# A change to a kernel

A Trainium2 kernel in raw Bass. Each change is traced through the code before it is run; then its result is given, and at the end why.

## The inputs

The reference program's inputs, by name, type and shape:

~~~text
x: float32 [8, 512, 512]
ctx_1024: float32 [8, 512, 512]
mask_BxSxS2_fk0: float32 [8, 512, 512]
L0_xattn_weights: float32 [512, 512]
L0_xattn_bias: float32 [512]
L0_ffn_weight_q: int8 [512, 512]
L0_ffn_weight_scale: float32 [512]
L0_ffn_bias: float32 [512]
~~~

## The kernel

This version passes the check below. Parts that the changes do not touch are left out, as marked.

~~~python
from contextlib import ExitStack
import concourse.bass as bass
from concourse import mybir
F32 = mybir.dt.float32
F32R = mybir.dt.float32r
BF16 = mybir.dt.bfloat16
I8 = mybir.dt.int8
I32 = mybir.dt.int32
ALU = mybir.AluOpType
ACT = mybir.ActivationFunctionType
AX_X = mybir.AxisListType.X
P = 128
D = 512
NT = D // P
BATCHES = 8
ROWS = 512
TILES = BATCHES * ROWS // P
PER_BATCH = ROWS // P
SCORE_DIV = 0.72
LN_EPS = 1e-5
QUANT_EPS = 1e-6
QMAX = 127.0
ROUND_MAGIC = 1.5 * 2.0 ** 23
BODY = 2 * PER_BATCH
PHASE = PER_BATCH
HEAD = -PER_BATCH
LOOP_FIRST = PER_BATCH
LOOPS = (TILES - 2 * PER_BATCH) // BODY
TAIL = LOOP_FIRST + LOOPS * BODY
TAIL_STEPS = PER_BATCH + 2
FILLS = 7
WARM_UPS = 7
LAST_WARM_UPS = 5
LAST = TILES - 1
HALF = D // 2
def exists(base, n):
    return not isinstance(base, int) or 0 <= base + n < TILES
def last_batch(base):
    return isinstance(base, int) and base == TAIL
def slot(n, ring):
    return (PHASE + n) % ring
def wait_count(eng, sem, base, n):
    if isinstance(base, int):
        if base + n > 0:
            eng.wait_ge(sem, base + n)
    else:
        assert LOOP_FIRST + n > 0
        eng.wait_ge(sem, base + n)
def wait_dma(eng, sems, base, n):
    ring = len(sems)
    uses = (PHASE + n) // ring + 1
    eng.wait_ge(sems[slot(n, ring)], base * (16 // ring) + (16 * uses - PHASE * (16 // ring)))
def run_steps(eng, step, tail_steps=TAIL_STEPS):
    for d in range(PER_BATCH, BODY):
        step(HEAD, d)
    with eng.Fori(0, LOOPS) as pair:
        base = eng.snap(pair * BODY + LOOP_FIRST)
        for d in range(BODY):
            step(base, d)
    for d in range(tail_steps):
        step(TAIL, d)
def xattn_ffn_kernel(nc, x, ctx_rows, mask, weights, attn_bias, weight_q, weight_scale, ffn_bias, out):
    x_rows = x.rearrange("b s d -> (b s) d")
    ctx_flat = ctx_rows.rearrange("b s d -> (b s) d")
    mask_rows = mask.rearrange("b q k -> (b q) k")
    out_rows = out.rearrange("b s d -> (b s) d")
    with ExitStack() as stack:
        def sb(name, shape, dt=F32):
            return stack.enter_context(nc.sbuf_tensor(name, shape, dt))
        def bank(name):
            return stack.enter_context(nc.psum_tensor(name, [P, D], F32))
        def sem(name):
            return stack.enter_context(nc.semaphore(name))
        def sems(name, n):
            return [sem(f"{name}{i}") for i in range(n)]
        identity = sb("identity", [P, P])
# ... lines 77 to 83 left out
        w_raw = sb("w_raw", [P, NT, D])
        w_hi = sb("w_hi", [P, NT, D], F32R)
        w_lo = sb("w_lo", [P, NT, D], F32R)
        attn_bias_col = sb("attn_bias_col", [P, NT])
# ... lines 88 to 92 left out
        wq_rows = sb("wq_rows", [P, NT, D], BF16)
        wq_t = sb("wq_t", [P, NT, D], BF16)
        wscale_wide = sb("wscale_wide", [P, D])
        ffn_bias_wide = sb("ffn_bias_wide", [P, D])
        x_in = sb("x_in", [P, 8, D])
        ctx_in = sb("ctx_in", [P, 4, D])
        mask_in = sb("mask_in", [P, 4, D])
        x_norm = sb("x_norm", [P, 2, D])
        xt_hi = sb("xt_hi", [P, 2, NT, P], F32R)
        xt_lo = sb("xt_lo", [P, 2, NT, P], F32R)
        x_plus = sb("x_plus", [P, 2, D])
        probs = sb("probs", [P, 2, D])
        pt_hi = sb("pt_hi", [P, 2, NT, P], F32R)
# ... lines 106 to 114 left out
        ct_hi = sb("ct_hi", [P, 2, NT, ROWS], F32R)
        ct_lo = sb("ct_lo", [P, 2, NT, ROWS], F32R)
# ... lines 117 to 131 left out
        abs_max = sb("abs_max", [P, 4])
        q_range = sb("q_range", [P, 4])
        inv_range = sb("inv_range", [P, 4])
        x_scale = sb("x_scale", [P, 4])
        neg_gain = sb("neg_gain", [P, 4])
        last_stats2 = sb("last_stats2", [P, 2, 6])
        last_x1_plus = sb("last_x1_plus", [P, D])
        last_out = sb("last_out", [P, D])
        ps_scores = bank("ps_scores")
        ps_xt = bank("ps_xt")
        ps_ct = bank("ps_ct")
        ps_vw = bank("ps_vw")
        ps_pt = bank("ps_pt")
        ps_attn = bank("ps_attn")
        ps_ut = bank("ps_ut")
        ps_ffn = bank("ps_ffn")
        first_ct_banks = [ps_ct, ps_vw, ps_pt, ps_attn]
        first_vw_banks = [ps_vw, ps_attn, ps_ut, ps_ffn]
        last_attn_banks = [ps_attn, ps_vw]
        last_ffn_banks = [ps_ct, ps_xt]
        x_loaded = sems("x_loaded", 8)
        ctx_loaded = sems("ctx_loaded", 4)
        mask_loaded = sems("mask_loaded", 4)
        out_stored = sems("out_stored", 2)
        last_stored = sem("last_stored")
        w_loaded = sems("w_loaded", NT)
        attn_bias_loaded = sem("attn_bias_loaded")
        wq_loaded = sem("wq_loaded")
        wscale_loaded = sem("wscale_loaded")
        ffn_bias_loaded = sem("ffn_bias_loaded")
        fills_done = sem("fills_done")
        ones_ready = sem("ones_ready")
# ... lines 164 to 171 left out
        bias_w_ready = sem("bias_w_ready")
        wq_rows_ready = sem("wq_rows_ready")
        wq_t_done = sem("wq_t_done")
        wq_t_ready = sem("wq_t_ready")
        scores_done = sem("scores_done")
        xt_done = sem("xt_done")
        ct_done = sem("ct_done")
        vw_done = sem("vw_done")
        pt_done = sem("pt_done")
        attn_done = sem("attn_done")
        ut_done = sem("ut_done")
        ffn_done = sem("ffn_done")
        stats1_ready = sem("stats1_ready")
# ... lines 185 to 192 left out
        ct_hi_ready = sem("ct_hi_ready")
        ct_lo_ready = sem("ct_lo_ready")
# ... lines 195 to 227 left out
        last_out_ready = sem("last_out_ready")
        def col(tile, n):
            k = slot(n, 4)
            return tile[:, k:k + 1]
        def batch_of(n):
            return slot(n, BODY) // PER_BATCH
        def is_tile(base, n, tile):
            return isinstance(base, int) and base + n == tile
        def ffn_bank(base, n):
            return ps_scores if is_tile(base, n, LAST - 1) else ps_ffn
        def half_of(h):
            return slice(h * HALF, (h + 1) * HALF)
        def flat(ap):
            return ap.rearrange("p t d -> p (t d)")
        block = stack.enter_context(nc.Block())
        @block.sync
        def _(sp):
            def load_x(tile, k):
                sp.dma_start(x_in[:, k, :], x_rows[bass.ds(tile, P), :]).then_inc(x_loaded[k], 16)
            def load_ctx(tile, k):
                sp.dma_start(ctx_in[:, k, :], ctx_flat[bass.ds(tile, P), :]).then_inc(ctx_loaded[k], 16)
            def load_mask(tile, k):
                sp.dma_start(mask_in[:, k, :], mask_rows[bass.ds(tile, P), :]).then_inc(mask_loaded[k], 16)
            load_x(0, 0)
            for t in range(PER_BATCH):
                load_ctx(t * P, t)
            for t in range(NT):
                sp.dma_start(w_raw[:, t, :], weights[t * P:(t + 1) * P, :]).then_inc(w_loaded[t], 16)
            load_x(1 * P, 1)
            sp.wait_ge(ct_done, 1)
            load_ctx(PER_BATCH * P, 0)
            load_mask(0, 0)
            load_x(2 * P, 2)
            with nc.allow_non_contiguous_dma(reason="512 bias values, one per partition and chunk"):
                sp.dma_start(attn_bias_col[:, :], attn_bias.rearrange("(t p) -> p t", p=P)) \
                    .then_inc(attn_bias_loaded, 16)
            sp.dma_start(wq_words[:, :, :], weight_q.rearrange("(t p) i -> p t i", p=P)).then_inc(wq_loaded, 16)
            load_x(3 * P, 3)
            load_mask(1 * P, 1)
            def load_ffn_constants():
                sp.dma_start(ffn_bias_wide[:, :], ffn_bias.rearrange("(a d) -> a d", a=1).to_broadcast([P, D])) \
                    .then_inc(ffn_bias_loaded, 16)
                sp.dma_start(wscale_wide[:, :], weight_scale.rearrange("(a d) -> a d", a=1).to_broadcast([P, D])) \
                    .then_inc(wscale_loaded, 16)
            def step(base, d, row):
                n = d + 4
                if exists(base, n):
                    wait_count(sp, x_norm_ready, base, n - 8 + 1)
                    wait_count(sp, x_plus_ready, base, n - 8 + 1)
                    load_x(row + n * P, slot(n, 8))
                if exists(base, n) and not is_tile(base, n, PER_BATCH):
                    wait_count(sp, ct_done, base, n - 4 + 1)
                    load_ctx(row + n * P, slot(n, 4))
                n = d + 2
                if exists(base, n):
                    wait_count(sp, probs_ready, base, n - 4 + 1)
                    load_mask(row + n * P, slot(n, 4))
                if is_tile(base, d, 0):
                    load_ffn_constants()
                n = d - 4
                if is_tile(base, n, LAST):
                    for h in range(2):
                        sp.wait_ge(last_out_ready, h + 2)
                        sp.dma_start(out_rows[LAST * P:TILES * P, half_of(h)], last_out[:, half_of(h)]) \
                            .then_inc(last_stored, 16)
                elif exists(base, n):
                    if is_tile(base, n, LAST - 1):
                        sp.wait_ge(last_out_ready, 1)
                    else:
                        wait_count(sp, out_ready, base, n + 1)
                    k = slot(n, 2)
                    sp.dma_start(out_rows[bass.ds(row + n * P, P), :], out_tile[:, k, :]) \
                        .then_inc(out_stored[k], 16)
# ... lines 301 to 309 left out
            sp.wait_ge(out_stored[0], 16 * (TILES // 2))
            sp.wait_ge(out_stored[1], 16 * (TILES // 2 - 1))
            sp.wait_ge(last_stored, 2 * 16)
        @block.tensor
        def _(pe):
            def warm_up(bank_, products):
                for _ in range(products):
                    nc.tensor.matmul(bank_[:, 0:P], ones[:, :], ones[:, :], start=True, stop=True)
            def transpose4(bank_, src, done, eye=identity):
                for t in range(NT):
                    last = nc.tensor.transpose(bank_[:, t * P:(t + 1) * P], src[:, t * P:(t + 1) * P], eye[:, :])
                last.then_inc(done, 1)
            def product3(bank_, lhs_hi, lhs_lo, rhs_hi, rhs_lo, done, before=None):
                for t in range(NT):
                    if before:
                        before(t)
                    nc.tensor.matmul(bank_, lhs_hi(t), rhs_hi(t), start=(t == 0), stop=False)
                    nc.tensor.matmul(bank_, lhs_hi(t), rhs_lo(t), start=False, stop=False)
                    last = nc.tensor.matmul(bank_, lhs_lo(t), rhs_hi(t), start=False, stop=(t == NT - 1))
                last.then_inc(done, 1)
            def first_scores():
                for h in range(2):
                    def pass_(lhs, rhs, first=False, last=False):
                        for t in range(NT):
                            product = nc.tensor.matmul(ps_scores[:, half_of(h)], lhs[:, 0, t, :],
                                                       rhs[:, 0, t, half_of(h)], start=(first and t == 0),
                                                       stop=(last and t == NT - 1))
                        return product
                    pe.wait_ge(xt_hi_ready, 1)
                    pe.wait_ge(ct_hi_ready, (h + 1) * PER_BATCH // 2)
                    pass_(xt_hi, ct_hi, first=True)
                    pe.wait_ge(xt_lo_ready, 1)
                    pass_(xt_lo, ct_hi)
                    pe.wait_ge(ct_lo_ready, (h + 1) * PER_BATCH // 2)
                    done = pass_(xt_hi, ct_lo, last=True)
                done.then_inc(scores_done, 1)
            def ctx_times_w(base, n, bank_):
                j = slot(n, PER_BATCH)
                half = batch_of(n)
                product3(bank_[:, :], lambda t: ct_hi[:, half, t, j * P:(j + 1) * P],
                         lambda t: ct_lo[:, half, t, j * P:(j + 1) * P],
                         lambda t: w_hi[:, t, :], lambda t: w_lo[:, t, :], vw_done,
                         before=(lambda t: pe.wait_ge(w_lo_ready, t + 1)) if is_tile(base, n, 0) else None)
            def bias_times_w():
                pe.wait_ge(bias_lo_ready, 1)
                pe.wait_ge(vw_lo_ready, 2)
                product3(ps_attn[:, :], lambda t: attn_bias_hi[:, t, :], lambda t: attn_bias_lo[:, t, :],
                         lambda t: w_hi[:, t, :], lambda t: w_lo[:, t, :], bias_w_done)
            def turn_ffn_weights():
                pe.wait_ge(identity16_ready, 1)
                pe.wait_ge(wq_rows_ready, 1)
                for i in range(NT):
                    into = (ps_ut, ps_ffn)[i // 2][:, :].bitcast(BF16)
                    for o in range(NT):
                        at = (i % 2) * D + o * P
                        last = nc.tensor.transpose(into[:, at:at + P], wq_rows[:, o, i * P:(i + 1) * P],
                                                   identity16[:, :])
                    if i % 2:
                        last.then_inc(wq_t_done, 1)
            pe.wait_ge(ones_ready, 1)
            warm_up(ps_ffn, WARM_UPS)
            pe.wait_ge(identity_ready, 1)
            for t in range(PER_BATCH):
                if t == PER_BATCH - 1:
                    pe.wait_ge(x_norm_ready, 1)
                    transpose4(ps_xt, x_norm[:, 0, :], xt_done)
                pe.wait_ge(ctx_loaded[t], 16)
                transpose4(first_ct_banks[t], ctx_in[:, t, :], ct_done)
            def step(base, d):
                if is_tile(base, d, 0):
                    first_scores()
                    for t in range(2):
                        ctx_times_w(base, d + t, first_vw_banks[t])
                elif exists(base, d):
# ... lines 384 to 386 left out
                    if slot(d, PER_BATCH) == 0:
                        wait_count(pe, ct_lo_ready, base, d + PER_BATCH)
                    wait_count(pe, probs_ready, base, d)
                    product3(ps_scores[:, :], lambda t: xt_hi[:, k, t, :], lambda t: xt_lo[:, k, t, :],
                             lambda t: ct_hi[:, half, t, :], lambda t: ct_lo[:, half, t, :], scores_done)
                if exists(base, d + 1):
                    n = d + 1
                    wait_count(pe, x_norm_ready, base, n + 1)
                    wait_count(pe, xt_lo_ready, base, n)
                    transpose4(ps_xt, x_norm[:, slot(n, 2), :], xt_done)
                if exists(base, d + 4):
                    n = d + 4
                    wait_dma(pe, ctx_loaded, base, n)
                    wait_count(pe, ct_lo_ready, base, n)
                    transpose4(ps_ct, ctx_in[:, slot(n, 4), :], ct_done)
                def turn_integers(n):
                    if is_tile(base, n, LAST):
                        pe.wait_ge(last_x1_int_ready, 1)
                    else:
                        wait_count(pe, x1_int_ready, base, n + 1)
                    wait_count(pe, xq_t_ready, base, n)
                    if is_tile(base, n, 0):
                        pe.wait_ge(wq_t_ready, 2)
                    transpose4(ps_ut[:, :].bitcast(BF16), x1_int[:, slot(n, 2), :], ut_done, identity16)
# ... lines 411 to 443 left out
                def turn_probs(n):
                    wait_count(pe, probs_ready, base, n + 1)
                    wait_count(pe, pt_lo_ready, base, n)
                    transpose4(ps_pt, probs[:, slot(n, 2), :], pt_done)
# ... lines 448 to 473 left out
                if exists(base, d + 4):
                    n = d + 4
                    wait_count(pe, ct_lo_ready, base, n + 1)
                    wait_count(pe, vw_lo_ready, base, n if not is_tile(base, n, PER_BATCH) else d + 1)
                    ctx_times_w(base, n, ps_vw)
                if is_tile(base, d, 1):
                    turn_ffn_weights()
            run_steps(pe, step)
        @block.scalar
        def _(act):
            def split_ctx(n, bank_):
                j = slot(n, PER_BATCH)
                nc.scalar.activation(ct_hi[:, batch_of(n), :, j * P:(j + 1) * P],
                                     bank_[:, :].rearrange("p (t k) -> p t k", t=NT),
                                     ACT.Copy).then_inc(ct_hi_ready, 1)
            def normalise(base, n):
                wait_count(act, shift1_ready, base, n + 1)
                wait_count(act, xt_done, base, n - 1)
                nc.scalar.activation(x_norm[:, slot(n, 2), :], x_in[:, slot(n, 8), :], ACT.Identity,
                                     bias=col(shift1, n), scale=col(rstd1, n)).then_inc(x_norm_ready, 1)
            def split_x(base, n):
                wait_count(act, xt_done, base, n + 1)
                nc.scalar.activation(flat(xt_hi[:, slot(n, 2), :, :]), ps_xt[:, :], ACT.Copy).then_inc(xt_hi_ready, 1)
            def split_vw(base, n, bank_):
                wait_count(act, vw_done, base, n + 1)
                nc.scalar.activation(vw_hi[:, batch_of(n), slot(n, PER_BATCH), :], bank_[:, :],
                                     ACT.Copy).then_inc(vw_hi_ready, 1)
            for t in range(PER_BATCH):
                if t == 1:
                    normalise(HEAD, PER_BATCH)
                if t == PER_BATCH // 2:
                    split_x(HEAD, PER_BATCH)
                act.wait_ge(ct_done, t + 1)
                split_ctx(PER_BATCH + t, first_ct_banks[t])
            for t in range(NT):
                act.wait_ge(w_loaded[t], 16)
                nc.scalar.activation(w_hi[:, t, :], w_raw[:, t, :], ACT.Copy).then_inc(w_hi_ready, 1)
            normalise(HEAD, PER_BATCH + 1)
            def step(base, d):
                def clear_integers(n):
                    wait_count(act, ut_done, base, n + 1)
                    wait_count(act, ffn_done, base, n - 1)
                    nc.scalar.activation(flat(xq_t[:, slot(n, 2), :, :]), ps_ut[:, :].bitcast(BF16)[:, 0:D],
                                         ACT.Copy).then_inc(xq_t_ready, 1)
                def round_integers(n):
                    wait_count(act, neg_gain_ready, base, n + 1)
                    nc.scalar.activation(x1_round[:, slot(n, 2), :], x1_neg[:, slot(n, 2), :], ACT.Identity,
                                         bias=round_magic[:, 0:1], scale=col(neg_gain, n)).then_inc(x1_round_ready, 1)
                    wait_count(act, x1_round_ready, base, n + 1)
                    wait_count(act, ut_done, base, n - 1)
                    nc.scalar.activation(x1_int[:, slot(n, 2), :], x1_round[:, slot(n, 2), :], ACT.Copy,
                                         bias=-ROUND_MAGIC).then_inc(x1_int_ready, 1)
                if exists(base, d):
                    wait_count(act, neg_max_ready, base, d + 1)
                    nc.scalar.activation(ps_scores[:, :], ps_scores[:, :], ACT.Exp, bias=col(neg_max, d),
                                         scale=1.0, accum_out=col(prob_sum, d)).then_inc(exp_ready, 1)
                if exists(base, d + 1):
                    split_x(base, d + 1)
                if exists(base, d + 4):
                    wait_count(act, ct_done, base, d + 5)
                    split_ctx(d + 4, ps_ct)
                if last_batch(base) and d > 0 and not is_tile(base, d - 2, LAST):
                    round_integers(d - 2)
                late = last_batch(base) and exists(base, d)
                if exists(base, d - 2) and not late:
                    clear_integers(d - 2)
                if exists(base, d + 2):
                    normalise(base, d + 2)
                if is_tile(base, d, 0):
                    for t in range(2):
                        split_vw(base, d + t, first_vw_banks[t])
                    act.wait_ge(bias_wide_ready, NT)
                    nc.scalar.activation(attn_bias_hi[:, :, :], attn_bias_wide[:, :, :],
                                         ACT.Copy).then_inc(bias_hi_ready, 1)
                if exists(base, d):
                    wait_count(act, pt_done, base, d + 1)
                    nc.scalar.activation(flat(pt_hi[:, slot(d, 2), :, :]), ps_pt[:, :],
                                         ACT.Copy).then_inc(pt_hi_ready, 1)
                if late:
                    clear_integers(d - 2)
                if is_tile(base, d, 0):
                    for t in range(2, PER_BATCH):
                        split_vw(base, d + t, first_vw_banks[t])
                    act.wait_ge(bias_w_done, 1)
                    nc.scalar.activation(bias_w[:, :], ps_attn[:, :], ACT.Copy).then_inc(bias_w_ready, 1)
                if exists(base, d - 1) and not is_tile(base, d - 1, LAST):
                    n = d - 1
                    wait_count(act, meanvar2_ready, base, n + 1)
                    nc.scalar.activation(x1_neg[:, slot(n, 2), :], x1[:, slot(n, 2), :], ACT.Identity,
                                         bias=meanvar2[:, slot(n, 4), 0:1], scale=-1.0).then_inc(x1_neg_ready, 1)
# ... lines 564 to 567 left out
                if is_tile(base, d, 1):
                    for i in range(2):
                        act.wait_ge(wq_t_done, i + 1)
                        nc.scalar.activation(flat(wq_t[:, 2 * i:2 * i + 2, :]), (ps_ut, ps_ffn)[i][:, :].bitcast(BF16),
                                             ACT.Copy).then_inc(wq_t_ready, 1)
            run_steps(act, step)
        @block.vector
        def _(dve):
            def lo_part(lo, whole, hi, ready):
                nc.vector.tensor_tensor(lo, whole, hi.bitcast(F32), ALU.subtract).then_inc(ready, 1)
            def split_x(base, n):
                wait_count(dve, xt_hi_ready, base, n + 1)
                lo_part(flat(xt_lo[:, slot(n, 2), :, :]), ps_xt[:, :], flat(xt_hi[:, slot(n, 2), :, :]), xt_lo_ready)
            def split_ctx(base, n, bank_):
                j = slot(n, PER_BATCH)
                wait_count(dve, ct_hi_ready, base, n + 1)
                lo_part(ct_lo[:, batch_of(n), :, j * P:(j + 1) * P], bank_[:, :].rearrange("p (t k) -> p t k", t=NT),
                        ct_hi[:, batch_of(n), :, j * P:(j + 1) * P], ct_lo_ready)
            def split_vw(base, n, bank_):
                j = slot(n, PER_BATCH)
                wait_count(dve, vw_hi_ready, base, n + 1)
                lo_part(vw_lo[:, batch_of(n), j, :], bank_[:, :], vw_hi[:, batch_of(n), j, :], vw_lo_ready)
            def x_statistics(base, n):
                wait_dma(dve, x_loaded, base, n)
                nc.vector.bn_stats(stats1[:, slot(n, 4), :], x_in[:, slot(n, 8), :]).then_inc(stats1_ready, 1)
                wait_count(dve, stats1_ready, base, n + 1)
            def x_mean_var(n):
                nc.vector.bn_aggr(meanvar1[:, slot(n, 4), :], stats1[:, slot(n, 4), :]).then_inc(meanvar1_ready, 1)
            x_statistics(HEAD, PER_BATCH)
            x_mean_var(PER_BATCH)
            for t in range(PER_BATCH):
                if t == PER_BATCH // 2:
                    split_x(HEAD, PER_BATCH)
                split_ctx(HEAD, PER_BATCH + t, first_ct_banks[t])
            for i in range(NT):
                dve.wait_ge(w_hi_ready, i + 1)
                lo_part(w_lo[:, i, :], w_raw[:, i, :], w_hi[:, i, :], w_lo_ready)
            for t in range(1, 3):
                x_statistics(HEAD, PER_BATCH + t)
                x_mean_var(PER_BATCH + t)
            def step(base, d):
                def scale_ffn(n):
                    wait_count(dve, ffn_done, base, n + 1)
                    wait_count(dve, x_scale_ready, base, n + 1)
                    if is_tile(base, n, 0):
                        dve.wait_ge(wscale_loaded, 16)
                    wait_count(dve, out_ready, base, n - 1)
                    nc.vector.scalar_tensor_tensor(out=ffn_out[:, slot(n, 2), :], in0=ffn_bank(base, n)[:, :],
                                                   scalar=col(x_scale, n), in1=wscale_wide[:, :], op0=ALU.mult,
                                                   op1=ALU.mult).then_inc(ffn_out_ready, 1)
                def split_probs(n):
                    wait_count(dve, pt_hi_ready, base, n + 1)
                    lo_part(flat(pt_lo[:, slot(n, 2), :, :]), ps_pt[:, :], flat(pt_hi[:, slot(n, 2), :, :]),
                            pt_lo_ready)
                def quantisation(n):
                    wait_count(dve, x1_neg_ready, base, n + 1)
                    nc.vector.tensor_reduce(col(abs_max, n), x1_neg[:, slot(n, 2), :], AX_X, ALU.max,
                                            apply_absolute_value=True).then_inc(abs_max_ready, 1)
                    wait_count(dve, abs_max_ready, base, n + 1)
                    wait_count(dve, rstd2_ready, base, n + 1)
                    nc.vector.tensor_scalar(col(q_range, n), col(abs_max, n), col(rstd2, n), QUANT_EPS,
                                            ALU.mult, ALU.max).then_inc(q_range_ready, 1)
                    wait_count(dve, q_range_ready, base, n + 1)
                    nc.vector.reciprocal(col(inv_range, n), col(q_range, n)).then_inc(inv_range_ready, 1)
                    nc.vector.tensor_scalar(col(x_scale, n), col(q_range, n), 1.0 / QMAX, None,
                                            ALU.mult).then_inc(x_scale_ready, 1)
                    wait_count(dve, inv_range_ready, base, n + 1)
                    nc.vector.tensor_scalar(col(neg_gain, n), col(inv_range, n), col(rstd2, n), -QMAX,
                                            ALU.mult, ALU.mult).then_inc(neg_gain_ready, 1)
# ... lines 637 to 656 left out
                def round_last():
                    n = LAST - TAIL
                    dve.wait_ge(neg_gain_ready, TILES)
                    nc.vector.tensor_scalar(x1_round[:, slot(n, 2), :], x1_neg[:, slot(n, 2), :], col(neg_gain, n),
                                            ROUND_MAGIC, ALU.mult, ALU.add).then_inc(last_x1_round_ready, 1)
                    dve.wait_ge(last_x1_round_ready, 1)
                    dve.wait_ge(ut_done, TILES - 2)
                    nc.vector.tensor_scalar(x1_int[:, slot(n, 2), :], x1_round[:, slot(n, 2), :], ROUND_MAGIC, None,
                                            ALU.subtract).then_inc(last_x1_int_ready, 1)
                def add_up_last_but_one():
                    k = slot(LAST - 1 - TAIL, 2)
                    dve.wait_ge(ffn_out_ready, LAST)
                    dve.wait_ge(x1_plus_ready, LAST)
                    dve.wait_ge(out_stored[k], 16 * (TILES // 2 - 1))
                    nc.vector.tensor_tensor(out_tile[:, k, :], ffn_out[:, k, :], x1_plus[:, k, :],
                                            ALU.add).then_inc(last_out_ready, 1)
                def finish_last():
                    n = LAST - TAIL
                    dve.wait_ge(x1_plus_ready, TILES)
                    for h in range(2):
                        dve.wait_ge(last_ffn_done, h + 1)
                        nc.vector.scalar_tensor_tensor(out=last_out[:, half_of(h)], in0=last_ffn_banks[h][:, 0:HALF],
                                                       scalar=col(x_scale, n), in1=wscale_wide[:, half_of(h)],
                                                       op0=ALU.mult, op1=ALU.mult).then_inc(last_ffn_out_ready, 1)
                        dve.wait_ge(last_ffn_out_ready, h + 1)
                        nc.vector.tensor_tensor(last_out[:, half_of(h)], last_out[:, half_of(h)],
                                                last_x1_plus[:, half_of(h)], ALU.add).then_inc(last_out_ready, 1)
                if exists(base, d):
                    wait_count(dve, scores_done, base, d + 1)
                    nc.vector.tensor_reduce(col(neg_max, d), ps_scores[:, :], AX_X, ALU.max,
                                            negate=True).then_inc(neg_max_ready, 1)
                if last_batch(base) and d > 0:
                    quantisation(d - 2)
                if is_tile(base, d - 2, LAST):
                    round_last()
                    scale_ffn(d - 4)
                    scale_ffn(d - 3)
                    add_up_last_but_one()
# ... lines 695 to 701 left out
                if exists(base, d + 3):
                    x_mean_var(d + 3)
                if exists(base, d):
                    nc.vector.reciprocal(col(inv_sum, d), col(prob_sum, d)).then_inc(inv_sum_ready, 1)
                if exists(base, d + 1):
                    split_x(base, d + 1)
                if exists(base, d + 4):
                    split_ctx(base, d + 4, ps_ct)
                if is_tile(base, d, 0):
                    for t in range(2):
                        split_vw(base, d + t, first_vw_banks[t])
                    dve.wait_ge(ones_ready, 1)
                    dve.wait_ge(attn_bias_loaded, 16)
                    for t in range(NT):
                        nc.vector.tensor_scalar(attn_bias_wide[:, t, :], ones[:, :], attn_bias_col[:, t:t + 1], None,
                                                ALU.mult).then_inc(bias_wide_ready, 1)
                    dve.wait_ge(bias_hi_ready, 1)
                    lo_part(attn_bias_lo[:, :, :], attn_bias_wide[:, :, :], attn_bias_hi[:, :, :], bias_lo_ready)
                if last_batch(base) and d > 0 and exists(base, d):
# ... lines 721 to 723 left out
                elif exists(base, d - 1):
# ... lines 725 to 734 left out
                    wait_count(dve, x1_ready, base, n + 1)
                    nc.vector.bn_stats(stats2[:, slot(n, 4), :], x1[:, slot(n, 2), :]).then_inc(stats2_ready, 1)
                    wait_count(dve, stats2_ready, base, n + 1)
                if exists(base, d - 2) and not last_batch(base):
                    scale_ffn(d - 2)
                if exists(base, d - 1) and not is_tile(base, d - 1, LAST):
                    n = d - 1
                    nc.vector.bn_aggr(meanvar2[:, slot(n, 4), :], stats2[:, slot(n, 4), :]).then_inc(meanvar2_ready, 1)
                if exists(base, d) and not is_tile(base, d, LAST):
                    split_probs(d)
# ... lines 745 to 755 left out
        def _(pool):
# ... lines 757 to 769 left out
            def norm_factors(base, n):
# ... lines 771 to 775 left out
                nc.gpsimd.tensor_tensor(col(var_eps1, n), scaled1[:, k, 1:2], eps1[:, :],
                                        ALU.add).then_inc(var_eps1_ready, 1)
                wait_count(pool, var_eps1_ready, base, n + 1)
                nc.gpsimd.tensor_tensor(col(rstd1, n), col(var_eps1, n), minus_half[:, :],
                                        ALU.pow).then_inc(rstd1_ready, 1)
                wait_count(pool, rstd1_ready, base, n + 1)
                nc.gpsimd.tensor_tensor(col(shift1, n), scaled1[:, k, 0:1], col(rstd1, n),
                                        ALU.mult).then_inc(shift1_ready, 1)
            for t in range(3):
                norm_factors(HEAD, PER_BATCH + t)
            pool.wait_ge(wq_loaded, 16)
            nc.gpsimd.tensor_copy(flat(wq_rows[:, :, :]), flat(wq_words[:, :, :]).bitcast(I8)) \
                .then_inc(wq_rows_ready, 1)
            def step(base, d):
                def add_up(n):
                    wait_count(pool, ffn_out_ready, base, n + 1)
                    wait_count(pool, x1_plus_ready, base, n + 1)
                    if not isinstance(base, int) or base + n >= 2:
                        wait_dma(pool, out_stored, base, n - 2)
                    nc.gpsimd.tensor_tensor(out_tile[:, slot(n, 2), :], ffn_out[:, slot(n, 2), :],
                                            x1_plus[:, slot(n, 2), :], ALU.add).then_inc(out_ready, 1)
                if exists(base, d + 3):
                    norm_factors(base, d + 3)
                if exists(base, d):
                    wait_dma(pool, x_loaded, base, d)
                    if is_tile(base, d, 0):
                        pool.wait_ge(bias_w_ready, 1)
                    wait_count(pool, x1_ready, base, d - 1)
                    nc.gpsimd.tensor_tensor(x_plus[:, slot(d, 2), :], x_in[:, slot(d, 8), :], bias_w[:, :],
                                            ALU.add).then_inc(x_plus_ready, 1)
                if last_batch(base) and d > 0 and exists(base, d):
                    add_up(d - 3)
                if exists(base, d - 1):
                    n = d - 1
                    wait_count(pool, meanvar2_ready, base, n + 1)
                    nc.gpsimd.tensor_tensor(col(var_eps2, n), meanvar2[:, slot(n, 4), 1:2], eps2[:, :],
                                            ALU.add).then_inc(var_eps2_ready, 1)
                    wait_count(pool, var_eps2_ready, base, n + 1)
                    nc.gpsimd.tensor_tensor(col(rstd2, n), col(var_eps2, n), minus_half[:, :],
                                            ALU.pow).then_inc(rstd2_ready, 1)
                    if is_tile(base, n, 0):
                        pool.wait_ge(ffn_bias_loaded, 16)
                    into = x1_plus[:, slot(n, 2), :]
                    if is_tile(base, n, LAST):
                        into = last_x1_plus[:, :]
                        pool.wait_ge(last_x1_ready, 2)
                    else:
                        wait_count(pool, x1_ready, base, n + 1)
                    nc.gpsimd.tensor_tensor(into, x1[:, slot(n, 2), :], ffn_bias_wide[:, :],
                                            ALU.add).then_inc(x1_plus_ready, 1)
                if last_batch(base):
                    if is_tile(base, d - 2, LAST):
                        add_up(d - 4)
                elif exists(base, d - 2):
                    add_up(d - 2)
            run_steps(pool, step)
_INS = ['x', 'ctx_1024', 'mask_BxSxS2_fk0', 'L0_xattn_weights', 'L0_xattn_bias', 'L0_ffn_weight_q',
        'L0_ffn_weight_scale', 'L0_ffn_bias']
def kernel(**inputs):
# ... lines 835 to 840 left out
    for name in _INS:
# ... lines 842 to 845 left out
        args.append(nc.dram_tensor(f"in_{name}_dram", a.shape, _mybir.dt.from_np(a.dtype), kind="ExternalInput").ap())
    shape = arrays["in_x_dram"].shape
    args.append(nc.dram_tensor("out_0_dram", shape, _mybir.dt.from_np(_np.dtype("float32")),
# ... lines 849 to 853 left out
~~~

## The check

Each version is built for the chip and then run in the instruction-level simulator with its race detector on. The run must end, and the outputs must be finite and agree with the reference within bounds. A version can fail by a data race, a semaphore race, a deadlock, NaN or inf, wrong values, a read of memory that it has not written, or a refusal by the build. The simulator fills memory that was never written with NaN and refuses most reads of bytes that still belong to an earlier tile.

## Change 1, to the kernel above

~~~diff
--- before.py
+++ after.py
@@ -12,6 +12,8 @@
 P = 128
 D = 512
 NT = D // P
+BLOCK = 32
+QUADS = P // BLOCK
 BATCHES = 8
 ROWS = 512
 TILES = BATCHES * ROWS // P
@@ -46,10 +48,10 @@
     else:
         assert LOOP_FIRST + n > 0
         eng.wait_ge(sem, base + n)
-def wait_dma(eng, sems, base, n):
+def wait_dma(eng, sems, base, n, dmas=1, skipped=0):
     ring = len(sems)
-    uses = (PHASE + n) // ring + 1
-    eng.wait_ge(sems[slot(n, ring)], base * (16 // ring) + (16 * uses - PHASE * (16 // ring)))
+    uses = (PHASE + n) // ring + 1 - skipped
+    eng.wait_ge(sems[slot(n, ring)], base * (16 * dmas // ring) + (16 * uses - PHASE * (16 // ring)) * dmas)
 def run_steps(eng, step, tail_steps=TAIL_STEPS):
     for d in range(PER_BATCH, BODY):
         step(HEAD, d)
@@ -96,6 +98,7 @@
         ffn_bias_wide = sb("ffn_bias_wide", [P, D])
         x_in = sb("x_in", [P, 8, D])
         ctx_in = sb("ctx_in", [P, 4, D])
+        ct_raw = sb("ct_raw", [P, 2, NT, P])
         mask_in = sb("mask_in", [P, 4, D])
         x_norm = sb("x_norm", [P, 2, D])
         xt_hi = sb("xt_hi", [P, 2, NT, P], F32R)
@@ -135,8 +138,8 @@
         x_scale = sb("x_scale", [P, 4])
         neg_gain = sb("neg_gain", [P, 4])
         last_stats2 = sb("last_stats2", [P, 2, 6])
-        last_x1_plus = sb("last_x1_plus", [P, D])
-        last_out = sb("last_out", [P, D])
+        last_x1_plus = ct_raw[:, 0, :, :].rearrange("p t q -> p (t q)")
+        last_out = ct_raw[:, 1, :, :].rearrange("p t q -> p (t q)")
         ps_scores = bank("ps_scores")
         ps_xt = bank("ps_xt")
         ps_ct = bank("ps_ct")
@@ -154,7 +157,8 @@
         mask_loaded = sems("mask_loaded", 4)
         out_stored = sems("out_stored", 2)
         last_stored = sem("last_stored")
-        w_loaded = sems("w_loaded", NT)
+        first_ctx_loaded = sems("first_ctx_loaded", PER_BATCH)
+        w_loaded = sem("w_loaded")
         attn_bias_loaded = sem("attn_bias_loaded")
         wq_loaded = sem("wq_loaded")
         wscale_loaded = sem("wscale_loaded")
@@ -175,7 +179,8 @@
         wq_t_ready = sem("wq_t_ready")
         scores_done = sem("scores_done")
         xt_done = sem("xt_done")
-        ct_done = sem("ct_done")
+        first_ct_done = sem("first_ct_done")
+        ct_raw_ready = sem("ct_raw_ready")
         vw_done = sem("vw_done")
         pt_done = sem("pt_done")
         attn_done = sem("attn_done")
@@ -245,22 +250,28 @@
             def load_x(tile, k):
                 sp.dma_start(x_in[:, k, :], x_rows[bass.ds(tile, P), :]).then_inc(x_loaded[k], 16)
             def load_ctx(tile, k):
-                sp.dma_start(ctx_in[:, k, :], ctx_flat[bass.ds(tile, P), :]).then_inc(ctx_loaded[k], 16)
+                rows = ctx_flat[bass.ds(tile, P), :].rearrange("(a i) d -> i a d", a=QUADS)
+                for b in range(QUADS):
+                    sp.dma_start(ctx_in[b * BLOCK:(b + 1) * BLOCK, k, :].rearrange("i (a c) -> i a c", a=QUADS),
+                                 rows[:, :, b * P:(b + 1) * P]).then_inc(ctx_loaded[k], 16)
             def load_mask(tile, k):
                 sp.dma_start(mask_in[:, k, :], mask_rows[bass.ds(tile, P), :]).then_inc(mask_loaded[k], 16)
             load_x(0, 0)
             for t in range(PER_BATCH):
-                load_ctx(t * P, t)
-            for t in range(NT):
-                sp.dma_start(w_raw[:, t, :], weights[t * P:(t + 1) * P, :]).then_inc(w_loaded[t], 16)
+                sp.dma_start(ctx_in[:, t, :], ctx_flat[t * P:(t + 1) * P, :]).then_inc(first_ctx_loaded[t], 16)
+            for b in range(QUADS):
+                sp.dma_start(w_raw[b * BLOCK:(b + 1) * BLOCK, :, :],
+                             weights[b * P:(b + 1) * P, :].rearrange("(t j) e -> j t e", t=NT)).then_inc(w_loaded, 16)
             load_x(1 * P, 1)
-            sp.wait_ge(ct_done, 1)
+            sp.wait_ge(first_ct_done, 1)
             load_ctx(PER_BATCH * P, 0)
             load_mask(0, 0)
             load_x(2 * P, 2)
             with nc.allow_non_contiguous_dma(reason="512 bias values, one per partition and chunk"):
-                sp.dma_start(attn_bias_col[:, :], attn_bias.rearrange("(t p) -> p t", p=P)) \
-                    .then_inc(attn_bias_loaded, 16)
+                for b in range(QUADS):
+                    sp.dma_start(attn_bias_col[b * BLOCK:(b + 1) * BLOCK, :],
+                                 attn_bias[b * P:(b + 1) * P].rearrange("(t j) -> j t", t=NT)) \
+                        .then_inc(attn_bias_loaded, 16)
             sp.dma_start(wq_words[:, :, :], weight_q.rearrange("(t p) i -> p t i", p=P)).then_inc(wq_loaded, 16)
             load_x(3 * P, 3)
             load_mask(1 * P, 1)
@@ -276,7 +287,10 @@
                     wait_count(sp, x_plus_ready, base, n - 8 + 1)
                     load_x(row + n * P, slot(n, 8))
                 if exists(base, n) and not is_tile(base, n, PER_BATCH):
-                    wait_count(sp, ct_done, base, n - 4 + 1)
+                    if is_tile(base, d, 1) or is_tile(base, d, 2) or is_tile(base, d, 3):
+                        sp.wait_ge(first_ct_done, base + n - 4 + 1)
+                    else:
+                        wait_count(sp, ct_raw_ready, base, n - 4 + 1 - PER_BATCH)
                     load_ctx(row + n * P, slot(n, 4))
                 n = d + 2
                 if exists(base, n):
@@ -338,10 +352,10 @@
                     pe.wait_ge(xt_hi_ready, 1)
                     pe.wait_ge(ct_hi_ready, (h + 1) * PER_BATCH // 2)
                     pass_(xt_hi, ct_hi, first=True)
+                    pe.wait_ge(ct_lo_ready, (h + 1) * PER_BATCH // 2)
+                    pass_(xt_hi, ct_lo)
                     pe.wait_ge(xt_lo_ready, 1)
-                    pass_(xt_lo, ct_hi)
-                    pe.wait_ge(ct_lo_ready, (h + 1) * PER_BATCH // 2)
-                    done = pass_(xt_hi, ct_lo, last=True)
+                    done = pass_(xt_lo, ct_hi, last=True)
                 done.then_inc(scores_done, 1)
             def ctx_times_w(base, n, bank_):
                 j = slot(n, PER_BATCH)
@@ -373,8 +387,12 @@
                 if t == PER_BATCH - 1:
                     pe.wait_ge(x_norm_ready, 1)
                     transpose4(ps_xt, x_norm[:, 0, :], xt_done)
-                pe.wait_ge(ctx_loaded[t], 16)
-                transpose4(first_ct_banks[t], ctx_in[:, t, :], ct_done)
+                pe.wait_ge(first_ctx_loaded[t], 16)
+                for i in range(NT):
+                    last = nc.tensor.transpose(first_ct_banks[t][:, i * P:(i + 1) * P],
+                                               ctx_in[:, t, :].rearrange("p (b t j) -> p t b j", b=QUADS, t=NT)[:, i],
+                                               identity[:, :])
+                last.then_inc(first_ct_done, 1)
             def step(base, d):
                 if is_tile(base, d, 0):
                     first_scores()
@@ -394,11 +412,6 @@
                     wait_count(pe, x_norm_ready, base, n + 1)
                     wait_count(pe, xt_lo_ready, base, n)
                     transpose4(ps_xt, x_norm[:, slot(n, 2), :], xt_done)
-                if exists(base, d + 4):
-                    n = d + 4
-                    wait_dma(pe, ctx_loaded, base, n)
-                    wait_count(pe, ct_lo_ready, base, n)
-                    transpose4(ps_ct, ctx_in[:, slot(n, 4), :], ct_done)
                 def turn_integers(n):
                     if is_tile(base, n, LAST):
                         pe.wait_ge(last_x1_int_ready, 1)
@@ -481,15 +494,16 @@
             run_steps(pe, step)
         @block.scalar
         def _(act):
-            def split_ctx(n, bank_):
+            def split_ctx(n, whole):
                 j = slot(n, PER_BATCH)
-                nc.scalar.activation(ct_hi[:, batch_of(n), :, j * P:(j + 1) * P],
-                                     bank_[:, :].rearrange("p (t k) -> p t k", t=NT),
+                nc.scalar.activation(ct_hi[:, batch_of(n), :, j * P:(j + 1) * P], whole,
                                      ACT.Copy).then_inc(ct_hi_ready, 1)
             def normalise(base, n):
                 wait_count(act, shift1_ready, base, n + 1)
                 wait_count(act, xt_done, base, n - 1)
-                nc.scalar.activation(x_norm[:, slot(n, 2), :], x_in[:, slot(n, 8), :], ACT.Identity,
+                nc.scalar.activation(x_norm[:, slot(n, 2), :].rearrange("p (t b j) -> p b t j", t=NT, b=QUADS),
+                                     x_in[:, slot(n, 8), :].rearrange("p (b t j) -> p b t j", t=NT, b=QUADS),
+                                     ACT.Identity,
                                      bias=col(shift1, n), scale=col(rstd1, n)).then_inc(x_norm_ready, 1)
             def split_x(base, n):
                 wait_count(act, xt_done, base, n + 1)
@@ -503,10 +517,10 @@
                     normalise(HEAD, PER_BATCH)
                 if t == PER_BATCH // 2:
                     split_x(HEAD, PER_BATCH)
-                act.wait_ge(ct_done, t + 1)
-                split_ctx(PER_BATCH + t, first_ct_banks[t])
+                act.wait_ge(first_ct_done, t + 1)
+                split_ctx(PER_BATCH + t, first_ct_banks[t][:, :].rearrange("p (t k) -> p t k", t=NT))
+            act.wait_ge(w_loaded, 16 * QUADS)
             for t in range(NT):
-                act.wait_ge(w_loaded[t], 16)
                 nc.scalar.activation(w_hi[:, t, :], w_raw[:, t, :], ACT.Copy).then_inc(w_hi_ready, 1)
             normalise(HEAD, PER_BATCH + 1)
             def step(base, d):
@@ -530,8 +544,8 @@
                 if exists(base, d + 1):
                     split_x(base, d + 1)
                 if exists(base, d + 4):
-                    wait_count(act, ct_done, base, d + 5)
-                    split_ctx(d + 4, ps_ct)
+                    wait_count(act, ct_raw_ready, base, d + 4 + 1 - PER_BATCH)
+                    split_ctx(d + 4, ct_raw[:, slot(d + 4, 2), :, :])
                 if last_batch(base) and d > 0 and not is_tile(base, d - 2, LAST):
                     round_integers(d - 2)
                 late = last_batch(base) and exists(base, d)
@@ -578,11 +592,17 @@
             def split_x(base, n):
                 wait_count(dve, xt_hi_ready, base, n + 1)
                 lo_part(flat(xt_lo[:, slot(n, 2), :, :]), ps_xt[:, :], flat(xt_hi[:, slot(n, 2), :, :]), xt_lo_ready)
-            def split_ctx(base, n, bank_):
-                j = slot(n, PER_BATCH)
-                wait_count(dve, ct_hi_ready, base, n + 1)
-                lo_part(ct_lo[:, batch_of(n), :, j * P:(j + 1) * P], bank_[:, :].rearrange("p (t k) -> p t k", t=NT),
-                        ct_hi[:, batch_of(n), :, j * P:(j + 1) * P], ct_lo_ready)
+            def split_first_ctx(t):
+                dve.wait_ge(ct_hi_ready, t + 1)
+                lo_part(ct_lo[:, batch_of(PER_BATCH + t), :, t * P:(t + 1) * P],
+                        first_ct_banks[t][:, :].rearrange("p (t k) -> p t k", t=NT),
+                        ct_hi[:, batch_of(PER_BATCH + t), :, t * P:(t + 1) * P], ct_lo_ready)
+            def turn_ctx(base, n):
+                wait_dma(dve, ctx_loaded, base, n, dmas=QUADS, skipped=1)
+                wait_count(dve, ct_lo_ready, base, n - 1)
+                nc.vector.transpose(ct_raw[:, slot(n, 2), :, :].rearrange("p t (a i) -> p t a i", a=QUADS),
+                                    ctx_in[:, slot(n, 4), :].rearrange("p (a t j) -> p t a j", a=QUADS, t=NT)) \
+                    .then_inc(ct_raw_ready, 1)
             def split_vw(base, n, bank_):
                 j = slot(n, PER_BATCH)
                 wait_count(dve, vw_hi_ready, base, n + 1)
@@ -598,7 +618,7 @@
             for t in range(PER_BATCH):
                 if t == PER_BATCH // 2:
                     split_x(HEAD, PER_BATCH)
-                split_ctx(HEAD, PER_BATCH + t, first_ct_banks[t])
+                split_first_ctx(t)
             for i in range(NT):
                 dve.wait_ge(w_hi_ready, i + 1)
                 lo_part(w_lo[:, i, :], w_raw[:, i, :], w_hi[:, i, :], w_lo_ready)
@@ -685,6 +705,8 @@
                     wait_count(dve, scores_done, base, d + 1)
                     nc.vector.tensor_reduce(col(neg_max, d), ps_scores[:, :], AX_X, ALU.max,
                                             negate=True).then_inc(neg_max_ready, 1)
+                if exists(base, d + 4):
+                    turn_ctx(base, d + 4)
                 if last_batch(base) and d > 0:
                     quantisation(d - 2)
                 if is_tile(base, d - 2, LAST):
@@ -705,13 +727,11 @@
                     nc.vector.reciprocal(col(inv_sum, d), col(prob_sum, d)).then_inc(inv_sum_ready, 1)
                 if exists(base, d + 1):
                     split_x(base, d + 1)
-                if exists(base, d + 4):
-                    split_ctx(base, d + 4, ps_ct)
                 if is_tile(base, d, 0):
                     for t in range(2):
                         split_vw(base, d + t, first_vw_banks[t])
                     dve.wait_ge(ones_ready, 1)
-                    dve.wait_ge(attn_bias_loaded, 16)
+                    dve.wait_ge(attn_bias_loaded, 16 * QUADS)
                     for t in range(NT):
                         nc.vector.tensor_scalar(attn_bias_wide[:, t, :], ones[:, :], attn_bias_col[:, t:t + 1], None,
                                                 ALU.mult).then_inc(bias_wide_ready, 1)
@@ -805,6 +825,13 @@
                                             ALU.add).then_inc(x_plus_ready, 1)
                 if last_batch(base) and d > 0 and exists(base, d):
                     add_up(d - 3)
+                if exists(base, d + 4):
+                    n = d + 4
+                    j = slot(n, PER_BATCH)
+                    wait_count(pool, ct_hi_ready, base, n + 1)
+                    nc.gpsimd.tensor_tensor(ct_lo[:, batch_of(n), :, j * P:(j + 1) * P], ct_raw[:, slot(n, 2), :, :],
+                                            ct_hi[:, batch_of(n), :, j * P:(j + 1) * P].bitcast(F32),
+                                            ALU.subtract).then_inc(ct_lo_ready, 1)
                 if exists(base, d - 1):
                     n = d - 1
                     wait_count(pool, meanvar2_ready, base, n + 1)
@@ -817,7 +844,7 @@
                         pool.wait_ge(ffn_bias_loaded, 16)
                     into = x1_plus[:, slot(n, 2), :]
                     if is_tile(base, n, LAST):
-                        into = last_x1_plus[:, :]
+                        into = last_x1_plus
                         pool.wait_ge(last_x1_ready, 2)
                     else:
                         wait_count(pool, x1_ready, base, n + 1)
~~~

### Trace

1. Hunks, in order.
   - Constants: `BLOCK = 32`, `QUADS = 4`.
   - `wait_dma` gains `dmas` and `skipped`.
   - `ct_raw` [P, 2, NT, P] F32 is added. `last_x1_plus` and `last_out` become views of its slots 0 and 1.
   - Semaphores: `w_loaded` becomes one. `first_ctx_loaded` (4), `first_ct_done` and `ct_raw_ready` are added, and `ct_done` goes.
   - sync: `load_ctx` is four DMAs of 32 partitions, the first four ctx tiles load plainly, and weights and bias load in four pieces. The ctx reuse wait changes.
   - tensor: `first_scores` changes its pass order, the first transposes read a strided view, and the per-step ctx transpose into `ps_ct` is removed.
   - scalar: `split_ctx` reads `ct_raw` in steps, and `normalise` writes permuted.
   - vector: `turn_ctx` is added, and the per-step `split_ctx` is removed.
   - Pool: it now writes `ct_lo` in steps.

2. Do all contraction operands share one feature order? Chunk t, partition b*32+j should hold feature b*128+t*32+j. Weights: `weights[b * P:(b + 1) * P, :]` under "(t j) e -> j t e" goes to partitions b*32+j, which agrees. The bias has the same form. `x_norm` is written at (t b j) from x at (b t j), so its chunk t transposes to partition b*32+j. The first ctx tiles use `"p (b t j) -> p t b j"[:, i]`, columns b*32+j again. Output columns e of W are untouched. All agree.

3. Does the block transpose produce the same layout? Piece b puts ctx[a*32+i, b*128+c] at `ctx_in[b*32+i, k, a*128+c]`. `turn_ctx` reads (t, a, j) with c = t*32+j. A 32×32 block transpose within quadrant b gives ct_raw[b*32+j, t, a*32+i] = ctx[a*32+i, b*128+t*32+j]. Example b=1, t=2, a=3, i=5, j=7: partition 39, row 101, feature 199, on both sides. The Trainium skill says the DVE transpose works in independent 32×32 blocks, which is what this needs. The partition range is always dim 0 of each DMA, so no later dim steps partitions.

4. DMA counts. Each ctx load adds 64, and tiles 0 to 3 do not touch `ctx_loaded`. The formula is 16*base + 64*((4+n)//4) - 64. Tile 4 (base -4, n 8): -64+192-64 = 64, first use. Tile 8 (base 4, n 4): 64+128-64 = 128. Tile 15 (base 4, n 11): 64+192-64 = 192, third use of slot 3. Tile 31 (base 20, n 11): 320+192-64 = 448, seventh use. Only full totals are waited for, and the next four DMAs on a slot are issued after its previous turn, so partial completions cannot fill in. `w_loaded` and `attn_bias_loaded` wait for 64 = all four. The default arguments leave `x_loaded` as before.

5. Reuse of `ctx_in`. Tile 4 waits `first_ct_done` 1. Tiles 5, 6, 7 come at base -4, d 5, 6, 7 and wait for 2, 3, 4. Tile 8 waits `ct_raw_ready` at 8-7 = 1, which is tile 4's turn. In the loop the argument is d-3, and 4+0-3 = 1 satisfies the assertion. Closed.

6. Reuse of `ct_raw`. Turn of tile T waits `ct_lo_ready` T-1, so tile T-2 is through Pool, and Pool had waited `ct_hi_ready`, so ScalarE's read is finished too. ScalarE waits `ct_raw_ready` at T-3: tile 4 gives 1, tile 31 gives 28 of 28. Closed.

7. Two engines now raise `ct_lo_ready`. Can a Pool increment stand in for one of DVE's four? Pool's first follows `ct_hi_ready` 5, hence `ct_raw_ready` 1, hence `turn_ctx` of tile 4. In DVE that comes after `wait_count(dve, scores_done, base, d + 1)`, and `first_scores` waited `ct_lo_ready` for 4. All four are in before Pool's first.

8. Overwrite of a `ct_hi`/`ct_lo` half. The removed PE transpose used to order this after older products. Tile d+4 replaces batch data last read by scores and `ctx_times_w` issued before scores(d). DVE turns only after `scores_done` reaches d+1, and ScalarE and Pool follow that turn. Matmuls complete in order by the Trainium skill's TensorE page. The order survives.

9. Can the waits close a cycle? At tile 0, Pool waits `bias_w_ready` before producing ct_lo(4), and PE needs ct_lo(4) in its closing `ctx_times_w(base, n, ps_vw)`. `bias_w` needs vw of tiles 0 to 3 and `bias_times_w`. The call places of the latter are left out, but nothing printed puts them after that closing product. DVE's turn of tile 4 needs only the early load and counts already reached. Middle trip, tile d=12: DVE turns 16 after scores(12), ScalarE splits after exp(12) and xt(13), and Pool has passed x_plus(12), needing `x1_ready` 11. None needs vw(16). SP's load of ctx 16 needs the turn of tile 12, from step 8. In the tail (base 28) d+4 does not exist. No cycle is seen.

10. The aliases. `ct_raw` adds 4096 bytes per partition and two 2048-byte buffers go: net zero. Pool writes `last_x1_plus` (slot 0, last tile 30) after `last_x1_ready` 2, far behind its own reads in tile 26's step. `last_out` (slot 1) is written after `x1_plus_ready` TILES, while ct_lo(31) was finished in tile 27's step. Both views are contiguous [P, 512], so `half_of(h)` slices work. The residual_last body is partly left out.

11. `first_scores`: start stays on xt_hi·ct_hi, stop moves to xt_lo·ct_hi, and each operand's wait precedes its pass. The half h=1 start clears bits only after half 0 is complete. `ps_ct` is reused only in the tail, long after its first splits.

12. Operand legality. `normalise` and `turn_ctx` have three free dims, which fit the 4-D layout. Pool reads SBUF only, in fp32, with all inputs from partition 0, and writes F32R as DVE did. The first PE transpose takes [P, 4, 32] against a [P, 128] output: 128 columns in number. Whether the builder takes that shape, or a 4-byte DVE transpose with this pattern, the Trainium skill does not say; element counts match and nothing printed contradicts it.

13. Weighing. No fault follows from the printed lines. The riskiest new access is the write of `ct_raw` and, through it, the overwriting of the ct halves; `wait_count(dve, ct_lo_ready, base, n - 1)` and the earlier `scores_done` wait close it. Remaining doubt is the build's view of the multi-dimensional transposes. The forecast is a pass.

Verdict before the run: it passes the check (chance of passing: 76 in 100).

### Result

The version was refused by the build.

~~~text
AssertionError: matmul: the stationary operand (lhsT) lowers to [[2048, 128], [128, 4], [1, 32]], which must be a [K, M] pattern with exactly one free dimension (got 3 dims including the partition dim); slice or rearrange lhsT so its free dims merge (the compiler back end: "RHS AP can only have one free dimension")
  line 877, in kernel: xattn_ffn_kernel(nc, *args)
  line 327, in xattn_ffn_kernel: @block.tensor
  line 392, in _: last = nc.tensor.transpose(first_ct_banks[t][:, i * P:(i + 1) * P],
~~~

## Trying a fix

The message rejects the stationary operand of a tensor-engine transpose: `[[2048, 128], [128, 4], [1, 32]]` is 128 partitions, then two free dims. They come from `ctx_in[:, t, :].rearrange("p (b t j) -> p t b j", b=QUADS, t=NT)[:, i]`, added by the change: four runs of 32 columns whose starts lie 128 apart. Since 128 is not 32, the dims cannot merge. Step 12 counted 128 columns but left that shape open. One repair is to supply each chunk as 128 adjacent columns, still ordered b*32+j. Reverting to plain chunks alone would break agreement with `w_hi` and `x_norm`. The DMA can place the runs in that order, so `transpose4` serves again. Splitting the transposes by quadrant would need partial outputs at four start partitions. Other printed stationary operands have one contiguous free dim.

~~~diff
--- before.py
+++ after.py
@@ -259,5 +259,8 @@
             load_x(0, 0)
             for t in range(PER_BATCH):
-                sp.dma_start(ctx_in[:, t, :], ctx_flat[t * P:(t + 1) * P, :]).then_inc(first_ctx_loaded[t], 16)
+                chunks = ctx_flat[t * P:(t + 1) * P, :].rearrange("p (b t j) -> t p b j", b=QUADS, t=NT)
+                for i in range(NT):
+                    sp.dma_start(ctx_in[:, t, i * P:(i + 1) * P].rearrange("p (b j) -> p b j", b=QUADS),
+                                 chunks[i, :, :, :]).then_inc(first_ctx_loaded[t], 16)
             for b in range(QUADS):
                 sp.dma_start(w_raw[b * BLOCK:(b + 1) * BLOCK, :, :],
@@ -388,10 +391,6 @@
                     pe.wait_ge(x_norm_ready, 1)
                     transpose4(ps_xt, x_norm[:, 0, :], xt_done)
-                pe.wait_ge(first_ctx_loaded[t], 16)
-                for i in range(NT):
-                    last = nc.tensor.transpose(first_ct_banks[t][:, i * P:(i + 1) * P],
-                                               ctx_in[:, t, :].rearrange("p (b t j) -> p t b j", b=QUADS, t=NT)[:, i],
-                                               identity[:, :])
-                last.then_inc(first_ct_done, 1)
+                pe.wait_ge(first_ctx_loaded[t], 16 * NT)
+                transpose4(first_ct_banks[t], ctx_in[:, t, :], first_ct_done)
             def step(base, d):
                 if is_tile(base, d, 0):
~~~

Each transpose now reads one contiguous run of 128 columns, and column b*32+j of chunk i holds feature b*128+i*32+j, as the weights do. Four DMAs raise each `first_ctx_loaded` to 64, the full total that the tensor engine awaits; SBUF use and the reuse wait on `first_ct_done` stay. The DMAs have at most three dims, like `load_ctx`. The main risk is the vector engine's fp32 transpose with its strided input, which the build had not yet reached. Chance of passing: 74 in 100.

The patched version passed the check.

The run confirms that the build takes the patched first loads and transposes. It also confirms the vector engine's fp32 transpose with its strided source, which the forecast doubted. The patched version was not run on a chip. The patch cures the fault and adds no order beyond the four full DMA totals. It gives up the four plain ctx loads for 16 DMAs with source runs of 32 columns. The 32-column transposes per quadrant that the try sets aside are another place to mend; no run tested them.

## Why change 1 failed

The rule comes from the build's message: the data of this transpose is the stationary operand, which must be a [K, M] pattern with exactly one free dimension. Before the change `transpose4` protected these lines, because it slices 128 adjacent columns per chunk. The reordering can be done where patterns may have more dims, as the patch does in the loads.

On a chip. The build refuses this version, so no program exists and nothing reaches a chip.

The trace in hindsight. Step 12 went wrong. It had the shape in hand, "The first PE transpose takes [P, 4, 32] against a [P, 128] output: 128 columns in number", and rested on "element counts match". It never wrote out the steps, so it did not ask whether the free dims merge. Every other printed source of a tensor-engine transpose and every other printed `lhsT` selects one run along the last dim, which made this the only stationary operand of its form.

Step 13 named the build's view of the multi-dimensional transposes as the remaining doubt, yet ranked the write of `ct_raw` and the overwriting of the ct halves as the riskiest access.

Step 12 also doubted the `turn_ctx` pattern. The patched version keeps it unchanged, with a source whose a and j cannot merge either, and it passes. So the one-free-dimension rule of the stationary operand does not bind the source of `nc.vector.transpose`. Step 2, which found one shared feature order, still holds after the patch.

To carry over. When a layout change makes a matmul's stationary operand, or a PE transpose's data, a rearranged slice, write out its step and count pairs and see whether the free dims merge into one. A matching element count does not show that.
